# A change to a kernel

A Trainium2 kernel in raw Bass. Each change is traced through the code before it is run; then its result is given, and at the end why.

## The inputs

From the reference program:

~~~python
kernel_name = 'mk_adj_resnorm_d1_adj_r2_cd0312'
_drawn_inputs = setup_inputs
def setup_inputs(seed: int=0):
    np.random.seed(seed)
    _w = jnp.asarray
    def _rec_inputs():
        import jax
        import jax.numpy as jnp
        _gk = jax.random.key(seed)
        x = -0.000929 + 1 * jax.random.normal(jax.random.fold_in(_gk, 1), (2048, 256), jnp.float32)
        _a = jax.random.bernoulli(jax.random.fold_in(_gk, 2), 0.00390625, (2048, 2048))
        _af = _a.astype(jnp.float32)
        _af = _af * jax.random.uniform(jax.random.fold_in(_gk, 3), (2048, 2048), jnp.float32, 0.05, 5.22011)
        adj = _af
        return (x, adj)
    x, adj = _rec_inputs()
    def _L0_gnn_setup():
        import jax, jax.numpy as jnp
        import numpy as np
        N = 1024
        HID = 256
        H = 8
        key = jax.random.key(seed)
        ks = jax.random.split(key, 8)
        x = jax.random.normal(ks[0], (N, HID), dtype=jnp.float32)
        sp = jax.random.normal(ks[1], (N, N), dtype=jnp.float32)
        zero_mask = jax.random.uniform(ks[2], (N, N)) < 0.2
        spatial_encoding = jnp.where(zero_mask, 0.0, sp)
        edge_encoding = jax.random.normal(ks[3], (N, N), dtype=jnp.float32)
        s = 1.0 / np.sqrt(HID)
        Wq = jax.random.normal(ks[4], (HID, HID * H), dtype=jnp.float32) * s
        Wk = jax.random.normal(ks[5], (HID, HID * H), dtype=jnp.float32) * s
        Wv = jax.random.normal(ks[6], (HID, HID * H), dtype=jnp.float32) * s
        Wout = jax.random.normal(ks[7], (HID * H, HID), dtype=jnp.float32) * (1.0 / np.sqrt(HID * H))
        return {'x': x, 'spatial_encoding': spatial_encoding, 'edge_encoding': edge_encoding, 'Wq': Wq, 'Wk': Wk, 'Wv': Wv, 'Wout': Wout}
    _L0_gnn_all = _L0_gnn_setup()
    _L0_gnn_in = {k: v for k, v in _L0_gnn_all.items() if k in ('Wq', 'Wk', 'Wv', 'Wout')}
    del _L0_gnn_all
    return {'x': x, 'adj': adj, 'L0_gnn_Wq': _L0_gnn_in['Wq'], 'L0_gnn_Wk': _L0_gnn_in['Wk'], 'L0_gnn_Wv': _L0_gnn_in['Wv'], 'L0_gnn_Wout': _L0_gnn_in['Wout']}
def setup_inputs(seed=0):
    import zlib
    import numpy as np
    out = dict(_drawn_inputs(seed))
    spreads = {}
    factors = {}
    for name, (base, spread) in spreads.items():
        noise = np.random.default_rng([zlib.crc32(name.encode()), seed]).standard_normal(out[name].shape)
        drawn = base * np.exp(spread * noise) if base else spread * noise
        out[name] = jnp.asarray(drawn.astype(out[name].dtype))
    for name, factor in factors.items():
        out[name] = (out[name] * factor).astype(out[name].dtype)
    return out
~~~

## The kernel

This version passes the check below.

~~~python
from contextlib import ExitStack
import concourse.bass as bass
from concourse import mybir
F32 = mybir.dt.float32
F32R = mybir.dt.float32r
U8 = mybir.dt.uint8
ALU = mybir.AluOpType
ACT = mybir.ActivationFunctionType
AX_X = mybir.AxisListType.X
P = 128
BANK = 512
HI, LO = 0, 1
BIG = 2.0 ** 100
FLOOR = -1.0e6
NO_FLOOR = -(2.0 ** 120)
LOWEST = -3.0e38
EPS = 1e-5
QUAD, QUADS = 32, 4
LAG = 3
RING = 6
SLOTS = 5
def graph_attention_layernorm(nc, x, adj, wq, wk, wv, wout, out):
    N, D = x.shape
    H = wq.shape[1] // D
    C = N // (N // H)
    R = N // H
    KC = D // P
    HALVES = R // P
    TILES = C * HALVES
    BANKS = N // BANK
    TPB = BANK // P
    CHUNKS = N // P
    ALL = H * TILES
    SCALE = float(D) ** -0.5
    assert C == H and KC == 2 and HALVES == 2 and BANKS == 4 and BANK == KC * R and TILES == 16
    with ExitStack() as ctx:
        def sem(name):
            return ctx.enter_context(nc.semaphore(name))
        def sbuf(name, shape, dt=F32, where=ctx):
            return where.enter_context(nc.sbuf_tensor(name, shape, dt))
        m_dram = nc.dram_tensor("m_dram", [TILES, P, N], F32, kind="Internal").ap()
        y_acc = sbuf("y_acc", [P, TILES, D])
        ident = sbuf("ident", [P, P])
        k_split = sbuf("k_split", [P, 2, KC, N], F32R)
        v_split = sbuf("v_split", [P, CHUNKS, 2, D], F32R)
        q_split = [sbuf(f"q_split{i}", [P, 2, KC, R], F32R) for i in range(2)]
        vt_split = [sbuf(f"vt_split{i}", [P, 2, KC, R], F32R) for i in range(2)]
        before = ExitStack()
        raw_places = []
        for i in range(SLOTS + 1):
            sbuf(f"high_place{i}", [P, KC, D], where=before)
            raw_places.append(sbuf(f"raw_w{i}", [P, KC, D], where=before))
        sbuf("high_place_x", [P, HALVES, D], where=before)
        raw_x = sbuf("raw_x", [P, HALVES, D], where=before)
        raw_slot, raw_wout = raw_places[:SLOTS], raw_places[SLOTS]
        before.close()
        w_slot = [sbuf(f"w_slot{i}", [P, 2, KC, D], F32R) for i in range(SLOTS)]
        w_out = sbuf("w_out", [P, 2, KC, D], F32R)
        x_t = sbuf("x_t", [P, 2, KC, R], F32R)
        m_sb = [sbuf(f"m_sb{i}", [P, N]) for i in range(2)]
        t_p = sbuf("t_p", [P, N])
        blocks = [sbuf(f"blocks{i}", [P, N]) for i in range(2)]
        p_turned = sbuf("p_turned", [P, N])
        p_split = [sbuf(f"p_split{i}", [P, 2, N], F32R) for i in range(2)]
        adj_place = [blocks[1][:, i * BANK:(i + 1) * BANK] for i in range(BANKS)]
        def turned_place(tau):
            return blocks[0 if tau <= TILES else tau % 2]
        def turned_before(tau):
            return tau - 1 if tau <= TILES else tau - 2 if tau > TILES + 1 else None
        by_pool, by_dve = {}, {}
        for a in range(TILES * BANKS):
            t, q = divmod(a, BANKS)
            kind = by_pool if q in ((2,) if t == 0 else (0, 1, 2)) else by_dve
            kind[a] = len(kind) + 1
        zero_mark = [sbuf(f"zero_mark{i}", [P, BANK], U8) for i in range(3)]
        small = sbuf("small", [P, 180])
        taken = [0]
        def part_of_small(n):
            taken[0] += n
            return small[:, taken[0] - n:taken[0]]
        maxima = part_of_small(TILES * (BANKS + 1)).rearrange("p (t b) -> p t b", t=TILES)
        neg_max, row_sum, floor_exp, rdenom, count, no_mask = (part_of_small(TILES) for _ in range(6))
        chunk_count = part_of_small(BANKS)
        ln = sbuf("ln", [P, 144])
        bn = ln[:, 0:6]
        mean_var = ln[:, 8:8 + 2 * TILES].rearrange("p (t s) -> p t s", s=2)
        var_eps, std, rstd, newton, inv = (ln[:, 64 + i * TILES:64 + (i + 1) * TILES] for i in range(5))
        y_bank = [ctx.enter_context(nc.psum_tensor(f"y_bank{i}", [P, BANK], F32)) for i in range(2)]
        bank = [ctx.enter_context(nc.psum_tensor(f"bank{i}", [P, BANK], F32)) for i in range(RING)]
        ident_filled, ident_ready = sem("ident_filled"), sem("ident_ready")
        x_loaded = sem("x_loaded")
        w_loaded = [sem(f"w_loaded{i}") for i in range(SLOTS)]
        w_hi, w_lo = sem("w_hi"), sem("w_lo")
        wout_loaded, wout_hi, wout_lo = sem("wout_loaded"), sem("wout_hi"), sem("wout_lo")
        y_early, y_late = sem("y_early"), sem("y_late")
        projected, proj_hi = sem("projected"), sem("proj_hi")
        scores_done = sem("scores_done")
        emptied = [sem(f"emptied{i}") for i in range(RING)]
        max_ready, exp_done, floor_done = sem("max_ready"), sem("exp_done"), sem("floor_done")
        turned = sem("turned")
        shuffled = [sem(f"shuffled{i}") for i in range(QUADS)]
        p_hi, p_lo = sem("p_hi"), sem("p_lo")
        denom_ready, rdenom_ready = sem("denom_ready"), sem("rdenom_ready")
        y_done, y_half, y_added = sem("y_done"), sem("y_half"), sem("y_added")
        adj_loaded = [sem(f"adj_loaded{i}") for i in range(4)]
        marked, m_scaled, m_by_pool, m_by_dve = sem("marked"), sem("m_scaled"), sem("m_by_pool"), sem("m_by_dve")
        counted, floor_part, floors = sem("counted"), sem("floor_part"), sem("floors")
        m_stored = sem("m_stored")
        m_loaded = [sem(f"m_loaded{i}") for i in range(2)]
        bn_ready, mv_ready, ln_var, ln_std = sem("bn_ready"), sem("mv_ready"), sem("ln_var"), sem("ln_std")
        ln_step, normed, stored = sem("ln_step"), sem("normed"), sem("stored")
        adj_rows = adj.rearrange("(f p c) j -> c f p j", f=HALVES, c=C)
        x_tokens = x.rearrange("(f p c) e -> f p c e", f=HALVES, c=C)
        out_tokens = out.rearrange("(f p c) e -> f p c e", f=HALVES, c=C)
        y_tokens = y_acc[:].rearrange("p (c f) e -> p f c e", f=HALVES)
        TERMS = [(a, b, k) for k in range(KC) for a, b in ((HI, HI), (HI, LO), (LO, HI))]
        home, nth, fills = {}, {}, [0] * RING
        def give_home(key):
            r = len(home) % RING
            fills[r] += 1
            home[key] = (r, fills[r])
            if key[0] != "s":
                nth[key] = len(nth)
        w_order = {}
        def in_order(key):
            give_home(key)
            if key[0] in ("k", "q", "vt"):
                w_order[key] = len(w_order)
        LAST_Q = 2 * (C - 2)
        TURN_X = LAST_Q + 1
        FIRST_V = {(0, 3): (("vt", 0), ("vt", 1)), (1, 0): (("v", 0), ("vt", 2)), (1, 1): (("v", 1), ("vt", 3)),
                   (1, 2): (("v", 2), ("vt", 4)), (1, 3): (("v", 3), ("vt", 5)), (2, 0): (("v", 4), ("vt", 6)),
                   (2, 1): (("v", 5), ("vt", 7)), (2, 2): (("v", 6),), (2, 3): (("v", 7),)}
        LATER_V = {(1, 3): (("vt", 0),), (2, 0): (("vt", 1),), (2, 1): (("v", 0), ("vt", 2), ("v", 1), ("vt", 3)),
                   (2, 2): (("v", 2), ("vt", 4)), (2, 3): (("v", 3), ("vt", 5)), (3, 0): (("v", 4), ("vt", 6)),
                   (3, 1): (("v", 5), ("vt", 7)), (3, 2): (("v", 6), ("v", 7))}
        FIRST_K = {(0, 0): (4, 5), (0, 1): (6, 7)}
        NEXT_K = {(TILES - 1, 0): (0,), (TILES - 1, 1): (1, 2), (TILES - 1, 2): (3, 4), (TILES - 1, 3): (5, 6)}
        def due(tau, b):
            h, t = divmod(tau, TILES)
            if h >= H:
                return
            for c in FIRST_K.get((t, b), ()) if h == 0 else ((C - 1,) if (t, b) == (0, 0) else ()):
                yield "k", h, c
            if t % 2 == 0 and t <= LAST_Q and b == (2 if tau == 0 else 1):
                yield "q", h, t // 2 + 1
            for kind, c in (LATER_V if h else FIRST_V).get((t, b), ()):
                yield kind, h, c
            if h + 1 < H:
                if (t, b) == (TURN_X, 1):
                    yield "x", h + 1
                if (t, b) == (TILES - 2, 2):
                    yield "q", h + 1, 0
                for c in NEXT_K.get((t, b), ()):
                    yield "k", h + 1, c
        START = (("k", 0, 0), ("k", 0, 1), ("q", 0, 0), ("k", 0, 2), ("k", 0, 3))
        in_order(("x", 0))
        for key in START:
            in_order(key)
        w_by = {}
        for tau in range(ALL):
            for b in range(BANKS):
                in_order(("s", tau, b))
                for key in due(tau, b):
                    in_order(key)
                w_by[tau, b] = len(w_order)
        w_keys = list(w_order)
        Y_LATE = TILES // 2
        EARLY_NORM = TILES - 3
        NORM_PARTS = [slice(0, EARLY_NORM), slice(EARLY_NORM, TILES - 1), slice(TILES - 1, TILES)]
        EARLY_OUT = EARLY_NORM // 2 * 2
        def q_slot(h, c):
            return q_split[(h * C + c) % 2]
        def halves(bank_ap):
            return bank_ap[:].rearrange("p (o r) -> p o r", o=2)
        def place_of(key, part):
            kind, h = key[0], key[1]
            if kind == "x":
                return x_t[:, part]
            if kind == "k":
                return k_split[:, part, :, key[2] * R:(key[2] + 1) * R]
            if kind == "q":
                return q_slot(h, key[2])[:, part]
            if kind == "vt":
                return vt_split[key[2] % 2][:, part]
            return v_split[:, key[2] * HALVES:(key[2] + 1) * HALVES, part, :]
        def w_of(key):
            return w_slot[w_order[key] % SLOTS]
        def rows_of(w, h):
            return w[h * R:(h + 1) * R, :].rearrange("(a p) e -> p a e", p=P)
        def quad(i):
            return slice(i * QUAD, (i + 1) * QUAD)
        def m_piece(a):
            t, q = divmod(a, BANKS)
            rows = BANK // C
            return m_sb[t % 2][:].rearrange("p (c r) -> p c r", c=C)[:, :, q * rows:(q + 1) * rows]
        def by_chunk(ap):
            return ap.rearrange("p (j i b) -> p j i b", i=QUADS, b=QUAD)
        with nc.Block() as block:
            @block.sync
            def _(sp):
                src = {"k": wk, "q": wq, "vt": wv}
                def load_x(h):
                    if h:
                        sp.wait_ge(projected, nth["q", h - 1, C - 1] + 1)
                    sp.dma_start(raw_x[:], rows_of(x, h)).then_inc(x_loaded, 16)
                loaded = [0]
                def load_w(upto):
                    while loaded[0] < min(upto, len(w_keys)):
                        n = loaded[0]
                        loaded[0] = n + 1
                        key = w_keys[n]
                        if n >= SLOTS:
                            sp.wait_ge(projected, nth[w_keys[n - SLOTS]] + 1)
                        columns = src[key[0]].rearrange("(k p) n -> p k n", p=P)[:, :, key[2] * D:(key[2] + 1) * D]
                        sp.dma_start(raw_slot[n % SLOTS][:], columns).then_inc(w_loaded[n % SLOTS], 16)
                def load_wout(h):
                    if h:
                        sp.wait_ge(projected, nth["v", h - 1, C - 1] + 1)
                    sp.dma_start(raw_wout[:], rows_of(wout, h)).then_inc(wout_loaded, 16)
                def m_of(a):
                    if a in by_pool:
                        sp.wait_ge(m_by_pool, by_pool[a])
                    else:
                        sp.wait_ge(m_by_dve, by_dve[a])
                def load_adj(t, q):
                    if t >= TILES:
                        return
                    if t:
                        m_of((t - 1) * BANKS + q)
                    sp.dma_start(adj_place[q], adj_rows[t // 2, t % 2][:, q * BANK:(q + 1) * BANK]
                                 ).then_inc(adj_loaded[q], 16)
                def store_m(t):
                    m_of(t * BANKS + 2)
                    m_of(t * BANKS + 3)
                    if t:
                        sp.wait_ge(m_stored, 16 * t)
                    sp.dma_start(m_dram[t], m_sb[t % 2][:]).then_inc(m_stored, 16)
                def load_y(c_first, c_stop, loaded_sem):
                    for f in range(HALVES):
                        sp.dma_start(y_tokens[:, f, c_first:c_stop], x_tokens[f][:, c_first:c_stop]
                                     ).then_inc(loaded_sem, 16)
                def shuffle(tau, i):
                    if i == 0:
                        sp.wait_ge(turned, tau + 1)
                    if tau:
                        sp.wait_ge(p_lo, 4 * (tau - 1) + i + 1)
                    for j in range(QUADS - 1):
                        sp.dma_start(p_turned[quad(j), i * BANK:(i + 1) * BANK],
                                     turned_place(tau)[quad(i), j * BANK:(j + 1) * BANK]).then_inc(shuffled[i], 16)
                load_x(0)
                load_w(2)
                load_adj(0, 0)
                load_w(4)
                load_adj(0, 1)
                load_w(5)
                load_adj(0, 2)
                load_adj(0, 3)
                load_w(SLOTS + 2)
                for q in range(BANKS):
                    load_adj(1, q)
                load_w(SLOTS + len(START))
                load_wout(0)
                for tau in range(ALL + 1):
                    h, t = divmod(tau, TILES)
                    if h == 0:
                        store_m(t)
                    if tau == 2:
                        load_y(0, Y_LATE // 2, y_early)
                    if tau == 6:
                        load_y(Y_LATE // 2, C, y_late)
                    for i in range(QUADS):
                        if tau < ALL:
                            load_w(w_by[tau, i] + SLOTS)
                        if tau:
                            shuffle(tau - 1, i)
                        if i == 1 and t == LAST_Q and h + 1 < H:
                            load_x(h + 1)
                    if h == 0:
                        for q in range(BANKS):
                            load_adj(t + 2, q)
                    if t == 5 and h + 1 < H:
                        load_wout(h + 1)
                assert loaded[0] == len(w_keys)
                def store_out(first, stop):
                    for f in range(HALVES):
                        sp.dma_start(out_tokens[f][:, first:stop], y_tokens[:, f, first:stop]).then_inc(stored, 16)
                sp.wait_ge(normed, 8)
                store_out(0, 4)
                sp.wait_ge(normed, EARLY_NORM)
                store_out(4, EARLY_OUT // 2)
                for t in range(EARLY_OUT, TILES):
                    sp.wait_ge(normed, t + 1)
                    sp.dma_start(out_tokens[t % 2][:, t // 2], y_tokens[:, t % 2, t // 2]).then_inc(stored, 16)
                sp.wait_ge(stored, 16 * (2 * HALVES + TILES - EARLY_OUT))
            @block.tensor
            def _(pe):
                def own(key):
                    r, fill = home[key]
                    if fill > 1:
                        pe.wait_ge(emptied[r], fill - 1)
                    return bank[r]
                def wait_emptied(key):
                    r, fill = home[key]
                    pe.wait_ge(emptied[r], fill)
                def project(key, left, right):
                    dst = own(key)
                    for o in range(2):
                        for i, (a, b, k) in enumerate(TERMS):
                            mm = nc.tensor.matmul(dst[:, o * R:(o + 1) * R], left[:, a, k, o * P:(o + 1) * P],
                                                  right[:, b, k, :], start=(i == 0), stop=(i == len(TERMS) - 1))
                    mm.then_inc(projected, 1)
                def project_x(key):
                    wait_emptied(("x", key[1]))
                    pe.wait_ge(w_lo, w_order[key] + 1)
                    project(key, w_of(key), x_t)
                def project_v(key):
                    kind, h, c = key
                    pe.wait_ge(wout_lo, h + 1)
                    wait_emptied(("vt", h, c))
                    project(key, vt_split[c % 2], w_out)
                def turn_x(h):
                    dst = own(("x", h))
                    pe.wait_ge(x_loaded, 16 * (h + 1))
                    for kc in range(KC):
                        for f in range(HALVES):
                            mm = nc.tensor.transpose(dst[:, kc * R + f * P:kc * R + (f + 1) * P],
                                                     raw_x[:, f, kc * P:(kc + 1) * P], ident[:])
                    mm.then_inc(projected, 1)
                def scores(tau, b):
                    h, t = divmod(tau, TILES)
                    f = t % 2
                    dst = own(("s", tau, b))
                    q = q_slot(h, t // 2)
                    if b == 0 and f == 0:
                        wait_emptied(("q", h, t // 2))
                    if t == 0:
                        wait_emptied(("k", h, 2 * b))
                        wait_emptied(("k", h, 2 * b + 1))
                    for i, (a, kk, k) in enumerate(TERMS):
                        mm = nc.tensor.matmul(dst[:], q[:, a, k, f * P:(f + 1) * P],
                                              k_split[:, kk, k, b * BANK:(b + 1) * BANK],
                                              start=(i == 0), stop=(i == len(TERMS) - 1))
                    mm.then_inc(scores_done, 1)
                def values(tau, g):
                    h, t = divmod(tau, TILES)
                    y = y_bank[tau % 2]
                    if g == 0:
                        pe.wait_ge(p_lo, 4 * (tau + 1))
                        if tau >= 2:
                            pe.wait_ge(y_added, tau - 1)
                    if t == 0:
                        wait_emptied(("v", h, 2 * g))
                        wait_emptied(("v", h, 2 * g + 1))
                    for j in range(TPB * g, TPB * (g + 1)):
                        hi, lo = (p_split[tau % 2][:, part, j * P:(j + 1) * P] for part in (HI, LO))
                        first, last = j == 0, j == CHUNKS - 1
                        if first:
                            nc.tensor.matmul(y[:], hi, v_split[:, j].rearrange("p s d -> p (s d)"),
                                             start=True, stop=False)
                        nc.tensor.matmul(y[:, 0:D], lo, v_split[:, j, HI], start=False, stop=False)
                        if not first:
                            mm = nc.tensor.matmul(y[:], hi, v_split[:, j].rearrange("p s d -> p (s d)"),
                                                  start=False, stop=last)
                    if g == BANKS - 1:
                        mm.then_inc(y_done, 1)
                pe.wait_ge(ident_ready, 1)
                turn_x(0)
                for key in START:
                    project_x(key)
                for tau in range(ALL + LAG):
                    for g in range(BANKS):
                        if tau < ALL:
                            scores(tau, g)
                        for key in due(tau, g):
                            if key[0] == "x":
                                turn_x(key[1])
                            elif key[0] == "v":
                                project_v(key)
                            else:
                                project_x(key)
                        if tau >= LAG:
                            values(tau - LAG, g)
            @block.gpsimd
            def _(pool):
                nc.gpsimd.memset(t_p[:, 0:P], 1.0).then_inc(ident_filled, 1)
                pool.wait_ge(ident_filled, 1)
                nc.gpsimd.affine_select(out=ident[:], in_=t_p[:, 0:P], compare_op=ALU.is_equal, fill=0.0, base=0,
                                        pattern=[[-1, P]], channel_multiplier=1).then_inc(ident_ready, 1)
                split = [0]
                def lo_w(upto):
                    while split[0] < min(upto, len(w_keys)):
                        n = split[0]
                        split[0] = n + 1
                        w = w_slot[n % SLOTS]
                        pool.wait_ge(w_hi, n + 1)
                        nc.gpsimd.tensor_tensor(w[:, LO], raw_slot[n % SLOTS][:], w[:, HI].bitcast(F32),
                                                ALU.subtract).then_inc(w_lo, 1)
                def lo_wout(h):
                    pool.wait_ge(wout_hi, h + 1)
                    nc.gpsimd.tensor_tensor(w_out[:, LO], raw_wout[:], w_out[:, HI].bitcast(F32),
                                            ALU.subtract).then_inc(wout_lo, 1)
                def lo_p(tau, i):
                    hi, lo = (by_chunk(p_split[tau % 2][:, part])[:, :, i, :] for part in (HI, LO))
                    pool.wait_ge(p_hi, 4 * tau + i + 1)
                    nc.gpsimd.tensor_tensor(lo, p_turned[:, i * BANK:(i + 1) * BANK].rearrange(
                        "p (j b) -> p j b", b=QUAD), hi.bitcast(F32), ALU.subtract).then_inc(p_lo, 1)
                def add_adj(t, q):
                    a = t * BANKS + q
                    pool.wait_ge(m_scaled, by_pool[a])
                    nc.gpsimd.tensor_tensor(m_piece(a), m_piece(a), adj_place[q].rearrange("p (r c) -> p c r", c=C),
                                            ALU.add).then_inc(m_by_pool, 1)
                lo_w(3)
                for key in START:
                    lo_w(w_order[key] + 4)
                    if key == START[2]:
                        add_adj(0, 2)
                for tau in range(ALL + LAG):
                    t = tau % TILES
                    for b in range(BANKS):
                        if 2 <= tau < ALL + 2 and b < 2:
                            lo_p(tau - 2, 2 * b)
                            lo_p(tau - 2, 2 * b + 1)
                        if tau + 1 < TILES and b:
                            add_adj(t + 1, b - 1)
                        for key in due(tau, b):
                            if key in w_order:
                                lo_w(w_order[key] + 3)
                    if t == 0 and tau < ALL:
                        lo_wout(tau // TILES)
            @block.scalar
            def _(act):
                split = [0]
                def hi_w(upto):
                    while split[0] < min(upto, len(w_keys)):
                        n = split[0]
                        split[0] = n + 1
                        w = w_slot[n % SLOTS]
                        act.wait_ge(w_loaded[n % SLOTS], 16 * (n // SLOTS + 1))
                        nc.scalar.activation(w[:, HI], raw_slot[n % SLOTS][:], ACT.Copy).then_inc(w_hi, 1)
                def hi_wout(h):
                    act.wait_ge(wout_loaded, 16 * (h + 1))
                    nc.scalar.activation(w_out[:, HI], raw_wout[:], ACT.Copy).then_inc(wout_hi, 1)
                def hi_of(key):
                    act.wait_ge(projected, nth[key] + 1)
                    nc.scalar.activation(place_of(key, HI), halves(bank[home[key][0]]), ACT.Copy,
                                         scale=SCALE / 2 if key[0] == "q" else 1.0).then_inc(proj_hi, 1)
                def exp_tile(tau):
                    t = tau % TILES
                    act.wait_ge(max_ready, tau + 1)
                    nc.scalar.activation(t_p[:], t_p[:], ACT.Exp, bias=neg_max[:, t:t + 1], scale=1.0,
                                         accum_out=row_sum[:, t:t + 1]).then_inc(exp_done, 1)
                    nc.scalar.activation(floor_exp[:, t:t + 1], maxima[:, t, BANKS:BANKS + 1], ACT.Exp,
                                         bias=neg_max[:, t:t + 1], scale=1.0).then_inc(floor_done, 1)
                def hi_p(tau, i):
                    if i == 0 and tau >= 2:
                        act.wait_ge(y_done, tau - 1)
                    act.wait_ge(shuffled[i], 64 * (tau + 1))
                    nc.scalar.activation(by_chunk(p_split[tau % 2][:, HI])[:, :, i, :],
                                         p_turned[:, i * BANK:(i + 1) * BANK].rearrange("p (j b) -> p j b", b=QUAD),
                                         ACT.Copy).then_inc(p_hi, 1)
                def sqrt_of(part, tiles):
                    act.wait_ge(ln_var, part + 1)
                    nc.scalar.activation(std[:, tiles], var_eps[:, tiles], ACT.Sqrt).then_inc(ln_std, 1)
                def load_m(tau):
                    if tau == TILES:
                        act.wait_ge(m_stored, 16 * TILES)
                    act.dma_start(m_sb[tau % 2][:], m_dram[tau % TILES]).then_inc(m_loaded[tau % 2], 16)
                def scale_mark(t, q):
                    a = t * BANKS + q
                    if t >= 2:
                        act.wait_ge(m_stored, 16 * (t - 1))
                        act.wait_ge(max_ready, t - 1)
                    act.wait_ge(marked, a + 1)
                    nc.scalar.activation(m_piece(a), zero_mark[q % 2][:].rearrange("p (r c) -> p c r", c=C), ACT.Copy,
                                         scale=-BIG).then_inc(m_scaled, 1)
                def shuffle(tau, i):
                    if i == 0:
                        act.wait_ge(turned, tau + 1)
                    if tau:
                        act.wait_ge(p_lo, 4 * (tau - 1) + i + 1)
                    j = QUADS - 1
                    act.dma_start(p_turned[quad(j), i * BANK:(i + 1) * BANK],
                                  turned_place(tau)[quad(i), j * BANK:(j + 1) * BANK]).then_inc(shuffled[i], 16)
                hi_w(1)
                hi_of(("x", 0))
                hi_w(3)
                for key in START:
                    hi_of(key)
                    hi_w(w_order[key] + 4)
                    if key == START[2]:
                        scale_mark(0, 2)
                for tau in range(ALL + LAG):
                    h, t = divmod(tau, TILES)
                    if 1 <= tau <= ALL:
                        exp_tile(tau - 1)
                    if TILES <= tau + 1 < ALL:
                        load_m(tau + 1)
                    for b in range(BANKS):
                        if 2 <= tau < ALL + 2 and b < 2:
                            hi_p(tau - 2, 2 * b)
                            hi_p(tau - 2, 2 * b + 1)
                        if tau + 1 < TILES and b < 3:
                            scale_mark(t + 1, b)
                        for key in due(tau, b):
                            hi_of(key)
                            if key in w_order:
                                hi_w(w_order[key] + 3)
                        if 1 <= tau <= ALL and b == 2:
                            for i in range(QUADS):
                                shuffle(tau - 1, i)
                    if t == 0 and tau < ALL:
                        hi_wout(h)
                    if tau == ALL:
                        sqrt_of(0, NORM_PARTS[0])
                sqrt_of(1, NORM_PARTS[1])
                sqrt_of(2, NORM_PARTS[2])
            @block.vector
            def _(dve):
                def lo_of(key):
                    r = home[key][0]
                    dve.wait_ge(proj_hi, nth[key] + 1)
                    hi = place_of(key, HI).bitcast(F32)
                    if key[0] == "q":
                        nc.vector.scalar_tensor_tensor(out=place_of(key, LO), in0=halves(bank[r]), scalar=SCALE / 2,
                                                       in1=hi, op0=ALU.mult, op1=ALU.subtract
                                                       ).then_inc(emptied[r], 1)
                    else:
                        nc.vector.tensor_tensor(place_of(key, LO), halves(bank[r]), hi, ALU.subtract
                                                ).then_inc(emptied[r], 1)
                def score(tau, b):
                    r, t = home["s", tau, b][0], tau % TILES
                    dve.wait_ge(scores_done, BANKS * tau + b + 1)
                    if b == 0 and tau >= TILES:
                        dve.wait_ge(m_loaded[tau % 2], 16 * (tau // 2 - TILES // 2 + 1))
                    if b == 0 and tau:
                        dve.wait_ge(turned, tau)
                    if tau < TILES and b == 0:
                        dve.wait_ge(m_by_pool, by_pool[tau * BANKS + 2])
                        dve.wait_ge(m_by_dve, by_dve[tau * BANKS + 3])
                    nc.vector.tensor_tensor_reduce(out=t_p[:, b * BANK:(b + 1) * BANK], in0=bank[r][:],
                                                   in1=m_sb[tau % 2][:, b * BANK:(b + 1) * BANK], scale=2.0,
                                                   scalar=LOWEST, op0=ALU.add, op1=ALU.max,
                                                   accum_out=maxima[:, t, b:b + 1]).then_inc(emptied[r], 1)
                def row_max(tau):
                    t = tau % TILES
                    for b in range(BANKS):
                        r, fill = home["s", tau, b]
                        dve.wait_ge(emptied[r], fill)
                    if tau < TILES:
                        dve.wait_ge(floors, tau + 1)
                    nc.vector.tensor_reduce(neg_max[:, t:t + 1], maxima[:, t], AX_X, ALU.max,
                                            negate=True).then_inc(max_ready, 1)
                def turn(tau):
                    if tau and turned_before(tau) is not None:
                        for i in range(QUADS):
                            dve.wait_ge(shuffled[i], 64 * (turned_before(tau) + 1))
                    elif tau:
                        dve.wait_ge(m_by_pool, len(by_pool))
                        dve.wait_ge(m_by_dve, len(by_dve))
                    dve.wait_ge(exp_done, tau + 1)
                    nc.vector.transpose(turned_place(tau)[:].rearrange("p (q j b) -> p j q b", q=QUADS, b=QUAD),
                                        t_p[:].rearrange("p (j q b) -> p j q b", q=QUADS, b=QUAD)
                                        ).then_inc(turned, 1)
                def denominator(tau):
                    t = tau % TILES
                    dve.wait_ge(floor_done, tau + 1)
                    nc.vector.scalar_tensor_tensor(out=row_sum[:, t:t + 1], in0=floor_exp[:, t:t + 1],
                                                   scalar=count[:, t:t + 1], in1=row_sum[:, t:t + 1],
                                                   op0=ALU.mult, op1=ALU.add).then_inc(denom_ready, 1)
                    dve.wait_ge(denom_ready, tau + 1)
                    nc.vector.reciprocal(rdenom[:, t:t + 1], row_sum[:, t:t + 1]).then_inc(rdenom_ready, 1)
                def add_y(tau):
                    t = tau % TILES
                    y = y_acc[:, t, :]
                    if tau == 0:
                        dve.wait_ge(y_early, 32)
                    if tau == Y_LATE:
                        dve.wait_ge(y_late, 32)
                    dve.wait_ge(rdenom_ready, tau + 1)
                    dve.wait_ge(y_done, tau + 1)
                    nc.vector.scalar_tensor_tensor(out=y, in0=y_bank[tau % 2][:, 0:D], scalar=rdenom[:, t:t + 1], in1=y,
                                                   op0=ALU.mult, op1=ALU.add).then_inc(y_half, 1)
                    dve.wait_ge(y_half, tau + 1)
                    nc.vector.scalar_tensor_tensor(out=y, in0=y_bank[tau % 2][:, D:2 * D], scalar=rdenom[:, t:t + 1],
                                                   in1=y, op0=ALU.mult, op1=ALU.add).then_inc(y_added, 1)
                def build(t, q):
                    a = t * BANKS + q
                    mark = zero_mark[q % 2 if a in by_pool else 2]
                    dve.wait_ge(adj_loaded[q], 16 * (t + 1))
                    if t:
                        dve.wait_ge(counted, t)
                    if a in by_pool and by_pool[a] > 2:
                        dve.wait_ge(m_scaled, by_pool[a] - 1)
                    if a in by_dve and by_dve[a] > 1:
                        dve.wait_ge(m_by_dve, by_dve[a] - 1)
                    nc.vector.tensor_scalar(mark[:], adj_place[q], 0.0, None, ALU.is_equal, ALU.add,
                                            accum_out=chunk_count[:, q:q + 1]).then_inc(marked, 1)
                    if a in by_dve:
                        if t >= 2:
                            dve.wait_ge(m_stored, 16 * (t - 1))
                        dve.wait_ge(marked, a + 1)
                        nc.vector.scalar_tensor_tensor(
                            out=m_piece(a), in0=mark[:].rearrange("p (r c) -> p c r", c=C), scalar=-BIG,
                            in1=adj_place[q].rearrange("p (r c) -> p c r", c=C),
                            op0=ALU.mult, op1=ALU.add).then_inc(m_by_dve, 1)
                    if q == BANKS - 1:
                        nc.vector.tensor_reduce(count[:, t:t + 1], chunk_count, AX_X, ALU.add).then_inc(counted, 1)
                        dve.wait_ge(counted, t + 1)
                        nc.vector.tensor_scalar(no_mask[:, t:t + 1], count[:, t:t + 1], 0.0, NO_FLOOR,
                                                ALU.is_equal, ALU.mult).then_inc(floor_part, 1)
                        dve.wait_ge(floor_part, t + 1)
                        nc.vector.tensor_scalar(maxima[:, t, BANKS:BANKS + 1], no_mask[:, t:t + 1], FLOOR, None,
                                                ALU.add).then_inc(floors, 1)
                def moments(t):
                    dve.wait_ge(y_added, (H - 1) * TILES + t + 1)
                    if t:
                        dve.wait_ge(mv_ready, t)
                    nc.vector.bn_stats(bn, y_acc[:, t, :]).then_inc(bn_ready, 1)
                    dve.wait_ge(bn_ready, t + 1)
                    nc.vector.bn_aggr(mean_var[:, t, :], bn).then_inc(mv_ready, 1)
                def all_vars(part, tiles):
                    dve.wait_ge(mv_ready, tiles.stop)
                    nc.vector.tensor_scalar(var_eps[:, tiles], mean_var[:, tiles, 1], EPS, None,
                                            ALU.add).then_inc(ln_var, 1)
                def inverse_std(part, tiles):
                    dve.wait_ge(ln_std, part + 1)
                    nc.vector.reciprocal(rstd[:, tiles], std[:, tiles]).then_inc(ln_step, 1)
                    dve.wait_ge(ln_step, 5 * part + 1)
                    nc.vector.tensor_tensor(newton[:, tiles], rstd[:, tiles], rstd[:, tiles],
                                            ALU.mult).then_inc(ln_step, 1)
                    dve.wait_ge(ln_step, 5 * part + 2)
                    nc.vector.tensor_tensor(inv[:, tiles], newton[:, tiles], var_eps[:, tiles],
                                            ALU.mult).then_inc(ln_step, 1)
                    dve.wait_ge(ln_step, 5 * part + 3)
                    nc.vector.tensor_scalar(newton[:, tiles], inv[:, tiles], -0.5, 1.5, ALU.mult,
                                            ALU.add).then_inc(ln_step, 1)
                    dve.wait_ge(ln_step, 5 * part + 4)
                    nc.vector.tensor_tensor(inv[:, tiles], newton[:, tiles], rstd[:, tiles],
                                            ALU.mult).then_inc(ln_step, 1)
                    dve.wait_ge(ln_step, 5 * part + 5)
                def normalise(tiles):
                    for t in range(tiles.start, tiles.stop):
                        nc.vector.tensor_scalar(y_acc[:, t, :], y_acc[:, t, :], mean_var[:, t, 0:1], inv[:, t:t + 1],
                                                ALU.subtract, ALU.mult).then_inc(normed, 1)
                lo_of(("x", 0))
                for q in range(BANKS):
                    build(0, q)
                    lo_of(START[q])
                lo_of(START[BANKS])
                for tau in range(ALL + LAG + 1):
                    t = tau % TILES
                    if tau > LAG:
                        add_y(tau - LAG - 1)
                        if tau - LAG - 1 >= (H - 1) * TILES:
                            moments((tau - LAG - 1) % TILES)
                    if tau + 1 < TILES:
                        build(t + 1, 0)
                    if 1 <= tau <= ALL:
                        turn(tau - 1)
                    for b in range(BANKS):
                        if tau < ALL:
                            score(tau, b)
                            if b == 0 and tau:
                                denominator(tau - 1)
                            if b == BANKS - 1:
                                row_max(tau)
                            if tau + 1 < TILES and b < BANKS - 1:
                                build(t + 1, b + 1)
                        for key in due(tau, b):
                            lo_of(key)
                    if tau == ALL:
                        denominator(tau - 1)
                        all_vars(0, NORM_PARTS[0])
                    if tau == ALL + 1:
                        inverse_std(0, NORM_PARTS[0])
                        normalise(NORM_PARTS[0])
                    if tau == ALL + LAG - 1:
                        all_vars(1, NORM_PARTS[1])
                        inverse_std(1, NORM_PARTS[1])
                        normalise(NORM_PARTS[1])
                all_vars(2, NORM_PARTS[2])
                inverse_std(2, NORM_PARTS[2])
                normalise(NORM_PARTS[2])
_INS = ["x", "adj", "L0_gnn_Wq", "L0_gnn_Wk", "L0_gnn_Wv", "L0_gnn_Wout"]
def kernel(**inputs):
    import numpy as _np
    import concourse.bacc as _bacc
    from concourse.bass_utils import run_bass_kernel_spmd as _run
    nc = _bacc.Bacc("TRN2", target_bir_lowering=False, num_devices=1)
    arrays, args = {}, []
    for name in _INS:
        a = _np.ascontiguousarray(inputs[name])
        arrays[f"in_{name}_dram"] = a
        args.append(nc.dram_tensor(f"in_{name}_dram", a.shape, mybir.dt.from_np(a.dtype), kind="ExternalInput").ap())
    args.append(nc.dram_tensor("out_0_dram", inputs["x"].shape, F32, kind="ExternalOutput").ap())
    graph_attention_layernorm(nc, *args)
    r = _run(nc, [arrays], core_ids=[0])
    return r.results[0]["out_0_dram"]
~~~

## The check

Each version is built for the chip and then run in the instruction-level simulator with its race detector on. The run must end, and the outputs must be finite and agree with the reference within bounds. A version can fail by a data race, a semaphore race, a deadlock, NaN or inf, wrong values, a read of memory that it has not written, or a refusal by the build. The simulator fills memory that was never written with NaN and refuses most reads of bytes that still belong to an earlier tile. The race detector takes semaphore waits and drains, with what follows from them, as order. Queue order serves between TensorE's matmuls and transposes, except in the row-tile case below; on another engine it does not order a compute instruction's write after an earlier compute instruction's read, whatever the distance. It also counts as data races, when nothing orders them, two engines on one PSUM bank and 32-partition quadrant, reads included; two matmuls from different row tiles of one tiling mode into one bank and quadrant; and two Pool instructions in which different Q7 cores both read or both write the same 16 partitions, the cores being counted from each operand's start partition. A wait on an engine's compute instruction covers its earlier compute instructions. Most reads of SBUF or PSUM bytes last written under another tensor's name are refused, padding included.

## Change 1, to the kernel above

~~~diff
--- before.py
+++ after.py
@@ -70,7 +70,7 @@
         by_pool, by_dve = {}, {}
         for a in range(TILES * BANKS):
             t, q = divmod(a, BANKS)
-            kind = by_pool if q in ((2,) if t == 0 else (0, 1, 2)) else by_dve
+            kind = by_pool if q in ((2,) if t == 0 else (1, 2, 3)) else by_dve
             kind[a] = len(kind) + 1
         zero_mark = [sbuf(f"zero_mark{i}", [P, BANK], U8) for i in range(3)]
         small = sbuf("small", [P, 180])
@@ -231,8 +231,8 @@
                     sp.dma_start(adj_place[q], adj_rows[t // 2, t % 2][:, q * BANK:(q + 1) * BANK]
                                  ).then_inc(adj_loaded[q], 16)
                 def store_m(t):
-                    m_of(t * BANKS + 2)
-                    m_of(t * BANKS + 3)
+                    for a in (t * BANKS, t * BANKS + 2, t * BANKS + 3):
+                        m_of(a)
                     if t:
                         sp.wait_ge(m_stored, 16 * t)
                     sp.dma_start(m_dram[t], m_sb[t % 2][:]).then_inc(m_stored, 16)
@@ -265,6 +265,7 @@
                     h, t = divmod(tau, TILES)
                     if h == 0:
                         store_m(t)
+                        load_adj(t + 2, 0)
                     if tau == 2:
                         load_y(0, Y_LATE // 2, y_early)
                     if tau == 6:
@@ -277,7 +278,7 @@
                         if i == 1 and t == LAST_Q and h + 1 < H:
                             load_x(h + 1)
                     if h == 0:
-                        for q in range(BANKS):
+                        for q in range(1, BANKS):
                             load_adj(t + 2, q)
                     if t == 5 and h + 1 < H:
                         load_wout(h + 1)
@@ -422,7 +423,7 @@
                             lo_p(tau - 2, 2 * b)
                             lo_p(tau - 2, 2 * b + 1)
                         if tau + 1 < TILES and b:
-                            add_adj(t + 1, b - 1)
+                            add_adj(t + 1, b)
                         for key in due(tau, b):
                             if key in w_order:
                                 lo_w(w_order[key] + 3)
@@ -500,7 +501,7 @@
                         if 2 <= tau < ALL + 2 and b < 2:
                             hi_p(tau - 2, 2 * b)
                             hi_p(tau - 2, 2 * b + 1)
-                        if tau + 1 < TILES and b < 3:
+                        if tau + 1 < TILES and b:
                             scale_mark(t + 1, b)
                         for key in due(tau, b):
                             hi_of(key)
@@ -536,8 +537,8 @@
                     if b == 0 and tau:
                         dve.wait_ge(turned, tau)
                     if tau < TILES and b == 0:
-                        dve.wait_ge(m_by_pool, by_pool[tau * BANKS + 2])
-                        dve.wait_ge(m_by_dve, by_dve[tau * BANKS + 3])
+                        dve.wait_ge(m_by_pool, max(n for a, n in by_pool.items() if a // BANKS == tau))
+                        dve.wait_ge(m_by_dve, max(n for a, n in by_dve.items() if a // BANKS == tau))
                     nc.vector.tensor_tensor_reduce(out=t_p[:, b * BANK:(b + 1) * BANK], in0=bank[r][:],
                                                    in1=m_sb[tau % 2][:, b * BANK:(b + 1) * BANK], scale=2.0,
                                                    scalar=LOWEST, op0=ALU.add, op1=ALU.max,
~~~

### Trace

1. Hunks in order.
 - `kind = by_pool if q in (... else (1, 2, 3))`: for t >= 1, quarter 3 moves to the Pool path and quarter 0 to the DVE path. It touches `by_pool`, `by_dve`, `zero_mark`, `m_sb` pieces and the branches in `build`.
 - `store_m`: waits for quarters 0, 2 and 3 through `m_by_pool` and `m_by_dve`.
 - `load_adj(t + 2, 0)` moves to just after `store_m(t)`. It touches `adj_place[0]` and `adj_loaded[0]`.
 - The later load loop becomes `range(1, BANKS)`.
 - Pool: `add_adj(t + 1, b)` for b = 1..3.
 - ACT: `scale_mark(t + 1, b)` for b = 1..3.
 - DVE `score`: waits on the largest Pool and DVE counts of the tile.

2. Numbering. Tile 0: Pool has (0,2)=1; DVE has (0,0)=1, (0,1)=2, (0,3)=3. Tile 1: Pool (1,1)=2, (1,2)=3, (1,3)=4; DVE (1,0)=4. Tile 15: Pool 44, 45, 46; DVE 18. ACT issues `scale_mark` in the order (0,2), (1,1), (1,2), (1,3), (2,1), and Pool adds in the same order. `m_scaled` and `m_by_pool` therefore match `by_pool`. DVE issues (0,0), (0,1), (0,3), (1,0), (2,0), matching `by_dve`.

3. Are mark buffers reused too early? Pool marks use `q % 2`: (0,2)→0, (1,1)→1, (1,2)→0, (1,3)→1, (2,1)→1. Build (1,1), n=2, has no `m_scaled` wait, but buffer 1 is unused before it. Build (1,2) waits `m_scaled` >= 2, (1,3) waits 3, and (2,1), n=5, waits 4, which is (1,3)'s read of buffer 1. The DVE buffer 2 at (1,0) waits `m_by_dve` >= 3. ACT reads `zero_mark[q % 2]`, the same choice.

4. Does the DVE write of piece (t,0) overtake readers of tile t-2 in `m_sb[t % 2]`? Build (2,0) runs at tau=1. The store is covered by `dve.wait_ge(m_stored, 16 * (t - 1))` = 16. The score reads are covered by `dve.wait_ge(emptied[r], fill)` in `row_max(0)`, in the previous trip. At t=15 the store wait is 224, store 13. For ACT's pieces, `max_ready` and `m_stored` serve.

5. `store_m` and `score`. Tile 0 waits DVE 1, Pool 1, DVE 3, all four pieces. Tile 1 waits DVE 4, Pool 3 and Pool 4; Pool 4 covers piece (1,1). `score(1, 0)` waits Pool 4 and DVE 4; `score(0, 0)` waits Pool 1 and DVE 3. All pieces are complete before a score reads them.

6. Can the moved load deadlock? On sp at tau=0, `load_adj(2, 0)` waits `m_by_dve` >= 4, made by build (1,0) at the top of DVE trip 0. That build needs `adj_loaded[0]` >= 32 from the prologue load and `counted` >= 1. At trip 7, `load_adj(9, 0)` waits for build (8,0), which needs `m_stored` >= 112, store 6; `store_m(7)` already waits for that. At trip 13 it loads tile 15, and from trip 14 the `t >= TILES` return applies. The weights that DVE trip t-1 needs were loaded in sp trip t-1, and the look-ahead is five, so no cycle appears.

7. Can ACT, Pool and DVE block each other now that marks come one b later? At tau=1, b=3, ACT waits `marked` for (2,3), which DVE issues after `score(1, 2)`. That build waits `m_scaled` for (2,2), done by ACT at b=2. ACT's shuffles at b=2 need `p_lo` from tau-2's split, which Pool issues before its b=1 add, and `turned`, which DVE issued at the trip's top. No circular wait is visible.

8. Which waits depended on quarter 3 being a DVE quarter? In `build`, the branch `if a in by_dve:` holds `dve.wait_ge(marked, a + 1)`. At q=3 this branch is now skipped for t >= 1. What follows is `if q == BANKS - 1: nc.vector.tensor_reduce(count[:, t:t + 1], chunk_count, AX_X, ALU.add)`. It reads all four columns of `chunk_count`, column 3 included. The producer of column 3 is the instruction just before it, `tensor_scalar(mark[:], ..., accum_out=chunk_count[:, q:q + 1]).then_inc(marked, 1)`.

9. Does another wait order that read? At build (1,3), a=7, the waits are `adj_loaded[3]` >= 32, `counted` >= 1 and `m_scaled` >= 3. All stand before the `tensor_scalar`. Nothing stands between it and the reduce. The `m_scaled` >= 3 wait covers columns 1 and 2 through ACT's own `marked` waits, and column 0 got its `marked` wait in the DVE branch of (1,0). Only column 3 is left open. The next wait, `counted` >= t+1, comes after the reduce.

10. Does DVE queue order close it? The Trainium skill's VectorE page says the per-op DRAIN does not make a same-engine read-after-write safe, and reports small results read stale when the next op follows with no semaphore. The check also takes waits and drains as order and grants queue order only to TensorE. The read of `chunk_count[:, 3:4]` at t=1 is therefore unordered with its write, and it repeats for t = 2..15. Tile 0 keeps its wait because (0,3) remains in `by_dve`.

11. Remaining places. The adj buffer: for t >= 2, `load_adj(t, 3)` now waits for Pool's add, whose chain through `m_scaled` and `marked` covers the DVE mark read. For quarter 0, the `m_by_dve` wait covers both DVE reads. `turn(17)` waits for the full `len(by_pool)` = 46 and `len(by_dve)` = 18 before overwriting `blocks[1]`. Pool operands stay in SBUF, so they are legal. No allocation changes.

12. Forecast: the missing order on `chunk_count` column 3 is in the fixed instruction stream at build (1,3), on every schedule, and is the first fault met. Stale counts could also give wrong values, but the detector would report the unordered pair first. A data race is expected.

Verdict before the run: it fails with a data race (chance of passing: 4 in 100).

### Result

The version failed with a data race.

~~~text
RaceCondition: Single-core race (core 0)
READ(small) without proper synchronization with prior op WRITE(small) which is DVE instruction #31, but this READ is only synchronized with DVE instructions through #26.
Prior Instruction I-20361 : DVE TensorScalarPtr wait:S[m_scaled]>=3 out=[dt.uint8@zero_mark1_set:[[512, 128], [1, 512]], dt.float32@small_set+179:[[180, 128], [1, 1]]] in=[dt.float32@blocks1_set+1536:[[2048, 128], [1, 512]], 0] op0=AluOpType.is_equal reverse0=False op1=AluOpType.add reverse1=False apply_transpose=False is_tensor_scalar_addr=False is_scalar_tensor_tensor=False is_tensor_tensor_scan=False negate_second_output=False  update:S[marked]++1
Current Instruction I-20362 : DVE TensorReduce out=[dt.float32@small_set+145:[[180, 128], [1, 1]]] in=[dt.float32@small_set+176:[[180, 128], [1, 4]]] op=AluOpType.add axis=AxisListType.X  update:S[counted]++1
~~~

## Trying a fix

Steps 8 to 10 found it: the READ is build (1,3)'s reduce over small columns 176 to 179, the WRITE its mark's `accum_out` in column 179. Change 1's `(1, 2, 3)` skips the `marked` wait; the reduce must wait for a + 1 on either path.

~~~diff
--- before.py
+++ after.py
@@ -607,4 +607,5 @@
                             op0=ALU.mult, op1=ALU.add).then_inc(m_by_dve, 1)
                     if q == BANKS - 1:
+                        dve.wait_ge(marked, a + 1)
                         nc.vector.tensor_reduce(count[:, t:t + 1], chunk_count, AX_X, ALU.add).then_inc(counted, 1)
                         dve.wait_ge(counted, t + 1)
~~~

Before the reduce at quarter 3, exactly a + 1 marks have been issued, so the wait is met by the mark just before it and covers all four columns. It adds no count, space or dependence on another engine; tile 0 merely waits twice. The remaining risk is a later fault hidden by the first, but the reuse of marks, `m_sb` and `adj_place`, recounted for the new split, stays ordered. Chance of passing: 91 in 100.

The patched version passed the check.

The pass confirms that the added wait orders the `chunk_count` read and that no second fault hid behind it in the simulator; the patched version was not run on a chip. It cures the fault. The whole change stays, and the reduce again waits for its mark, as in the kernel before the change. For tile 0 the wait repeats one already made. Hoisting the wait above `if a in by_dve:` would also do, but would add waits at the other Pool quarters.

## Why change 1 failed

The deciding rule, from the check and the Trainium skill's VectorE page, is that queue order does not make a same-engine read see the earlier write. Before the change quarter 3 was always in `by_dve`, so that branch's wait protected the reduce. The page measured stale reads on trn2 for similar pairs of instructions, though not for this one, so on a chip this read may be stale. The effect on this output is probably small: `count` only feeds a zero test and the `floor_exp` term.

The trace in hindsight. Steps 8 to 10 decided it, and they hold: they name the skipped wait, the column and the first build hit.

Recounts hold: 46 Pool and 18 DVE pieces, waits of 2, 3 and 4 for the mark buffers, 224 at t=15, 112 for store 6. The pass of the patched version supports, for the simulator, steps 3 to 7 and 11 on mark buffers, `m_sb` reuse, the moved load and the cross-engine waits. Step 12's wrong values from stale counts were only a possibility, and the added wait removes their source.

To carry over. When work moves from one branch to another, list the waits inside the branch left behind and check whether a later instruction outside the branch, on the same engine or on one that waits for it, relied on them, accumulator outputs included.
